# Moving the late cross-layer sums from GpSimd folds to ScalarE and VectorE, with the closing tensor-engine order rearranged

A Trainium2 kernel in raw Bass, reviewed for correctness before it was run.

## The reference

~~~python
import numpy as np
import jax
import jax.numpy as jnp
def _softmax(x, axis=-1):
    return jax.nn.softmax(x, axis=axis)
def _gelu(x):
    return jax.nn.gelu(x, approximate=True)
def _silu(x):
    return jax.nn.silu(x)
def _sigmoid(x):
    return jax.nn.sigmoid(x)
def _layernorm(x, axis=-1, eps=1e-05):
    m = jnp.mean(x, axis=axis, keepdims=True)
    v = jnp.var(x, axis=axis, keepdims=True)
    return (x - m) / jnp.sqrt(v + eps)
def _scatter_add(tgt, idx, src, axis=0):
    return tgt.at[idx].add(src)
def _segment_sum(src, seg, n):
    return jax.ops.segment_sum(src, seg, n)
kernel_name = 'mk_dlrm_tower_d1_rec_r8_147a77'
def setup_inputs(seed: int=0):
    np.random.seed(seed)
    _w = jnp.asarray
    def _rec_inputs():
        import jax
        import jax.numpy as jnp
        _tk = jax.random.key(seed)
        dense_ctx = jax.random.normal(jax.random.fold_in(_tk, 190), (512, 16), jnp.float32)
        ids = jnp.stack([jax.random.randint(jax.random.fold_in(_tk, 200 + f), (512,), 0, v, jnp.int32) for f, v in enumerate([1250, 1250, 12500, 1000, 12500, 1250, 12500, 1000, 1250, 1250, 1250, 12500, 12500, 1250, 12500, 12500])], axis=1)
        tbl_0 = 0.05 * jax.random.normal(jax.random.fold_in(_tk, 500 + 0), (1250, 256), jnp.float32)
        tbl_1 = 0.05 * jax.random.normal(jax.random.fold_in(_tk, 500 + 1), (1250, 256), jnp.float32)
        tbl_2 = 0.05 * jax.random.normal(jax.random.fold_in(_tk, 500 + 2), (12500, 256), jnp.float32)
        tbl_3 = 0.05 * jax.random.normal(jax.random.fold_in(_tk, 500 + 3), (1000, 256), jnp.float32)
        tbl_4 = 0.05 * jax.random.normal(jax.random.fold_in(_tk, 500 + 4), (12500, 256), jnp.float32)
        tbl_5 = 0.05 * jax.random.normal(jax.random.fold_in(_tk, 500 + 5), (1250, 256), jnp.float32)
        tbl_6 = 0.05 * jax.random.normal(jax.random.fold_in(_tk, 500 + 6), (12500, 256), jnp.float32)
        tbl_7 = 0.05 * jax.random.normal(jax.random.fold_in(_tk, 500 + 7), (1000, 256), jnp.float32)
        tbl_8 = 0.05 * jax.random.normal(jax.random.fold_in(_tk, 500 + 8), (1250, 256), jnp.float32)
        tbl_9 = 0.05 * jax.random.normal(jax.random.fold_in(_tk, 500 + 9), (1250, 256), jnp.float32)
        tbl_10 = 0.05 * jax.random.normal(jax.random.fold_in(_tk, 500 + 10), (1250, 256), jnp.float32)
        tbl_11 = 0.05 * jax.random.normal(jax.random.fold_in(_tk, 500 + 11), (12500, 256), jnp.float32)
        tbl_12 = 0.05 * jax.random.normal(jax.random.fold_in(_tk, 500 + 12), (12500, 256), jnp.float32)
        tbl_13 = 0.05 * jax.random.normal(jax.random.fold_in(_tk, 500 + 13), (1250, 256), jnp.float32)
        tbl_14 = 0.05 * jax.random.normal(jax.random.fold_in(_tk, 500 + 14), (12500, 256), jnp.float32)
        tbl_15 = 0.05 * jax.random.normal(jax.random.fold_in(_tk, 500 + 15), (12500, 256), jnp.float32)
        _rk = jax.random.fold_in(_tk, 7)
        W_top1 = 0.125 * jax.random.normal(jax.random.fold_in(_tk, 801), (64, 512), jnp.float32)
        W_top2 = 0.0441942 * jax.random.normal(jax.random.fold_in(_tk, 802), (512, 256), jnp.float32)
        W_top3 = 0.0625 * jax.random.normal(jax.random.fold_in(_tk, 803), (256, 1), jnp.float32)
        b_top1 = jnp.zeros((512,), jnp.float32)
        b_top2 = jnp.zeros((256,), jnp.float32)
        return (dense_ctx, ids, tbl_0, tbl_1, tbl_2, tbl_3, tbl_4, tbl_5, tbl_6, tbl_7, tbl_8, tbl_9, tbl_10, tbl_11, tbl_12, tbl_13, tbl_14, tbl_15, W_top1, b_top1, W_top2, b_top2, W_top3)
    dense_ctx, ids, tbl_0, tbl_1, tbl_2, tbl_3, tbl_4, tbl_5, tbl_6, tbl_7, tbl_8, tbl_9, tbl_10, tbl_11, tbl_12, tbl_13, tbl_14, tbl_15, W_top1, b_top1, W_top2, b_top2, W_top3 = _rec_inputs()
    def _L0_rec_setup():
        import jax, jax.numpy as jnp
        import numpy as np
        B, F, E = (512, 16, 256)
        N_LAYERS = 3
        key = jax.random.key(seed)
        k1, k2, k3 = jax.random.split(key, 3)
        x = jax.random.normal(k1, (B, F, E), dtype=jnp.float32)
        Ws = jax.random.normal(k2, (N_LAYERS, F, F * F), dtype=jnp.float32) * 0.05
        bs = jax.random.normal(k3, (N_LAYERS, F), dtype=jnp.float32) * 0.05
        return {'x': x, 'Ws': Ws, 'bs': bs}
    _L0_rec_all = _L0_rec_setup()
    _L0_rec_in = {k: v for k, v in _L0_rec_all.items() if k in ('Ws', 'bs')}
    del _L0_rec_all
    return {'dense_ctx': dense_ctx, 'ids': ids, 'tbl_0': tbl_0, 'tbl_1': tbl_1, 'tbl_2': tbl_2, 'tbl_3': tbl_3, 'tbl_4': tbl_4, 'tbl_5': tbl_5, 'tbl_6': tbl_6, 'tbl_7': tbl_7, 'tbl_8': tbl_8, 'tbl_9': tbl_9, 'tbl_10': tbl_10, 'tbl_11': tbl_11, 'tbl_12': tbl_12, 'tbl_13': tbl_13, 'tbl_14': tbl_14, 'tbl_15': tbl_15, 'W_top1': W_top1, 'b_top1': b_top1, 'W_top2': W_top2, 'b_top2': b_top2, 'W_top3': W_top3, 'L0_rec_Ws': _L0_rec_in['Ws'], 'L0_rec_bs': _L0_rec_in['bs']}
def reference(dense_ctx, ids, tbl_0, tbl_1, tbl_2, tbl_3, tbl_4, tbl_5, tbl_6, tbl_7, tbl_8, tbl_9, tbl_10, tbl_11, tbl_12, tbl_13, tbl_14, tbl_15, W_top1, b_top1, W_top2, b_top2, W_top3, L0_rec_Ws, L0_rec_bs):
    import jax
    import jax.numpy as jnp
    def _L0_rec_ref(x, Ws, bs):
        import jax, jax.numpy as jnp
        import numpy as np
        B, F, E = (512, 16, 256)
        N_LAYERS = 3
        B_, F_, E_ = x.shape
        n_layers = Ws.shape[0]
        xk = x
        outs = []
        for i in range(n_layers):
            z = jnp.einsum('bfe,bge->bfge', x, xk).reshape(B_, F_ * F_, E_)
            z = jnp.swapaxes(z, 1, 2)
            z = jnp.einsum('bcl,oc->bol', z, Ws[i]) + bs[i][None, :, None]
            z = jax.nn.relu(z)
            z = jnp.sum(z, axis=-1)
            outs.append(z)
            xk = jnp.broadcast_to(z[:, :, None], (B_, F_, E_))
        return jnp.concatenate(outs, axis=1)
    e = jnp.stack([tbl_0[ids[:, 0]], tbl_1[ids[:, 1]], tbl_2[ids[:, 2]], tbl_3[ids[:, 3]], tbl_4[ids[:, 4]], tbl_5[ids[:, 5]], tbl_6[ids[:, 6]], tbl_7[ids[:, 7]], tbl_8[ids[:, 8]], tbl_9[ids[:, 9]], tbl_10[ids[:, 10]], tbl_11[ids[:, 11]], tbl_12[ids[:, 12]], tbl_13[ids[:, 13]], tbl_14[ids[:, 14]], tbl_15[ids[:, 15]]], axis=1)
    z = _L0_rec_ref(e, L0_rec_Ws, L0_rec_bs)
    z = z.reshape(z.shape[0], -1)
    h = jnp.concatenate([z, dense_ctx], axis=1)
    h = jnp.maximum(h @ W_top1 + b_top1, 0.0)
    h = jnp.maximum(h @ W_top2 + b_top2, 0.0)
    y = h @ W_top3
    return y
_drawn_inputs = setup_inputs
def setup_inputs(seed=0):
    import zlib
    import numpy as np
    out = dict(_drawn_inputs(seed))
    spreads = {'b_top1': (0.0, 2.0), 'b_top2': (0.0, 2.0)}
    factors = {'dense_ctx': 8.0}
    for name, (base, spread) in spreads.items():
        noise = np.random.default_rng([zlib.crc32(name.encode()), seed]).standard_normal(out[name].shape)
        drawn = base * np.exp(spread * noise) if base else spread * noise
        out[name] = jnp.asarray(drawn.astype(out[name].dtype))
    for name, factor in factors.items():
        out[name] = (out[name] * factor).astype(out[name].dtype)
    return out
~~~

## The kernel before

This version passed the check below.

~~~python
from contextlib import ExitStack
import numpy as np
import concourse.bass as bass
from concourse import mybir
F32 = mybir.dt.float32
I32 = mybir.dt.int32
ACT = mybir.ActivationFunctionType
ALU = mybir.AluOpType
AX = mybir.AxisListType
B, F, E = 512, 16, 256
P = 128
GB = P // F
NT = 4
UB = NT * GB
NU = B // UB
NV = 4
EH = 64
NC = E // EH
NQ = 2
HB = UB // NQ
HC = P
CB = 2
SB = NQ * CB
NJ = 4
TR = P // NJ
PAIRS = F * (F - 1) // 2
COLS = PAIRS + F
YC = CB * COLS
NS = NU + 1
NPR = 3
H1, H2 = 512, 256
HC1, HC2 = H1 // P, H2 // P
ROWS = 96
KROWS = ROWS + F
VOCAB = [1250, 1250, 12500, 1000, 12500, 1250, 12500, 1000, 1250, 1250, 1250, 12500, 12500, 1250,
         12500, 12500]
FIRST_PAIR = {8: 0, 4: 64, 2: 96, 1: 112}
ROOT_HALF = float(np.sqrt(np.float32(0.5)))
POOL_ROWS = {0: 0, NU - 2: 6, NU - 1: 7}
STAGES = [(s, l) for s in range(NU + 1) for l in range(2) if 0 <= s - l < NU]
SPREADS = [tuple(h for h in STAGES if h[0] == s) for s in range(NU - 1)] + [(h,) for h in STAGES[-3:]]
FOLDS = [((NU - 3, 1), (0, SB)), ((NU - 2, 1), (0, SB)), ((NU - 1, 1), (2, SB))]
DVE_SUMS = [(NU - 1, 0), (NU, 1)]
ACT_SUMS = [h for h in STAGES if (h, (0, SB)) not in FOLDS and h != (NU - 4, 1)]
ACT_SUMS.insert(ACT_SUMS.index((NU - 3, 0)) + 1, (NU - 4, 1))
DVE_BLOCKS = 2
CHUNKS = [(0, 3), (3, 3), (6, 3), (9, 4), (13, 3)]
LAST = len(CHUNKS) - 1
SELECT, HIDDEN1, HIDDEN2, OUTPUT = range(4)
FIRST_PIECE = (0, 1, 1 + HC1, 1 + HC1 + HC2)
DVE_PIECES = [(3, HIDDEN2, 0), (3, HIDDEN2, 1), (LAST, HIDDEN1, 1), (LAST, HIDDEN1, 3), (LAST, HIDDEN2, 1)]
def layer_pieces(k, phase):
    return [(k, phase, c) for c in range((1, HC1, HC2, 1)[phase])]
MLP_STEPS = {
    6: layer_pieces(0, SELECT),
    7: layer_pieces(0, HIDDEN1),
    8: layer_pieces(0, HIDDEN2),
    9: layer_pieces(0, OUTPUT) + layer_pieces(1, SELECT),
    10: layer_pieces(1, HIDDEN1),
    11: layer_pieces(1, HIDDEN2),
    12: layer_pieces(1, OUTPUT) + layer_pieces(2, SELECT),
    13: layer_pieces(2, HIDDEN1),
}
def pool_rows(n):
    return POOL_ROWS.get(n, 4)
def psum_done(piece):
    _, phase, c = piece
    return FIRST_PIECE[phase] + c + 1
def sbuf_done(piece):
    k, phase, c = piece
    of = sum((layer_pieces(k, p) for p in range(4)), [])
    return sum((q in DVE_PIECES) == (piece in DVE_PIECES) for q in of[:of.index(piece) + 1])
def build(nc, table, ids, vocab, ident, mask_g, spread, sel, w0, w1l, w2l, b0row, bias,
          w1, b1, w2, b2, w3, dense, out):
    ctx = ExitStack()
    with ctx:
        def sb(name, shape, dt=F32):
            return ctx.enter_context(nc.sbuf_tensor(name, shape, dt))
        def pb(name, shape):
            return ctx.enter_context(nc.psum_tensor(name, shape, F32))
        def sem(name):
            return ctx.enter_context(nc.semaphore(name))
        ids_sb = sb("ids_sb", [P, B // GB], I32)
        vocab_sb = sb("vocab_sb", [P, 3])
        idf = sb("idf", [P, B // GB])
        idw = sb("idw", [P, B // GB])
        idx = sb("idx", [P, B // GB], I32)
        X = sb("X", [P, NV, NT, E])
        XT = sb("XT", [P, NV, NQ, NC, HC])
        PR = sb("PR", [P, 2, NQ, NC, GB, COLS])
        U = sb("U", [P, (NS + 2) * 2 * SB * F])
        zz = sb("zz", [P, NS + 1, 2 * SB])
        z2 = sb("z2", [P, NU, SB])
        zx = sb("zx", [P, 3 * SB, F])
        prod = sb("prod", [P, NPR, 2 * SB, F, F])
        ident_sb = sb("ident_sb", [P, P])
        mask_g_sb = sb("mask_g_sb", [P, F])
        spread_sb = sb("spread_sb", [P, P])
        sel_sb = sb("sel_sb", [P, 2 * NJ, TR])
        w0_sb = sb("w0_sb", [P, NC, TR])
        w1l_sb = sb("w1l_sb", [P, NC, TR])
        w2l_sb = sb("w2l_sb", [P, NC, TR])
        b0row_sb = sb("b0row_sb", [1, TR])
        minus_half = sb("minus_half", [1, CB * F])
        bias_sb = sb("bias_sb", [P, 3])
        floor_sb = sb("floor_sb", [P, 3])
        lifted_sb = sb("lifted_sb", [P, 3])
        bias2 = sb("bias2", [P, 1])
        w1_sb = sb("w1_sb", [KROWS, H1])
        b1_sb = sb("b1_sb", [P, HC1])
        w2_sb = sb("w2_sb", [P, HC1, H2])
        b2_sb = sb("b2_sb", [P, HC2])
        w3_sb = sb("w3_sb", [P, HC2])
        H = sb("H", [KROWS, B])
        h1 = sb("h1", [P, HC1, B])
        h2 = sb("h2", [P, HC2, B])
        y_sb = sb("y_sb", [1, B])
        T = pb("T", [P, 2, NQ, NC, HC])
        Y = pb("Y", [P, 2, 512])
        YD = pb("YD", [P, 512])
        ZB = pb("ZB", [P, 512])
        zb = ZB[:, 0:2 * SB * F].rearrange("q (b g) -> q b g", g=F)
        zb_last = Y[:, 0, 0:SB * F].rearrange("q (b g) -> q b g", g=F)
        mask_g_ps = ZB[:, P:P + F]
        ids_in = sem("ids_in")
        vocab_in = sem("vocab_in")
        ident_in = sem("ident_in")
        bias_in = sem("bias_in")
        spread_in = sem("spread_in")
        consts_in = sem("consts_in")
        weights_in = sem("weights_in")
        dense_in = sem("dense_in")
        index_ready = sem("index_ready")
        dve_step = sem("dve_step")
        bias2_ready = sem("bias2_ready")
        minus_half_ready = sem("minus_half_ready")
        gathered = [[sem(f"gathered{v}{q}") for q in range(NQ)] for v in range(NV)]
        transposed = sem("transposed")
        xt_ready = sem("xt_ready")
        squared = sem("squared")
        dve_products = sem("dve_products")
        pool_products = sem("pool_products")
        u_ready = sem("u_ready")
        u_read = sem("u_read")
        y_ready = sem("y_ready")
        z0_ready = sem("z0_ready")
        mask_ready = sem("mask_ready")
        zx_ready = sem("zx_ready")
        zb_ready = sem("zb_ready")
        prod_ready = sem("prod_ready")
        act_summed = sem("act_summed")
        dve_summed = sem("dve_summed")
        pool_step = sem("pool_step")
        folded = sem("folded")
        fold_summed = sem("fold_summed")
        mlp_psum = [sem(f"mlp_psum{k}") for k in range(len(CHUNKS))]
        mlp_sbuf = [sem(f"mlp_sbuf{k}") for k in range(len(CHUNKS))]
        mlp_dve = [sem(f"mlp_dve{k}") for k in range(len(CHUNKS))]
        stored = sem("stored")
        def wait(eng, s, value):
            if value > 0:
                eng.wait_ge(s, value)
        def halves_filled(n):
            return NQ * (n + 1)
        def dve_done(n, h=NQ - 1):
            return n + 1 if n < NU - 1 else NU + h
        def pool_done(n, h=NQ - 1):
            return n if n < NU - 1 else NU - 1 + h
        def blocks(halves):
            return SB * halves[0][1], SB * (halves[-1][1] + 1)
        def spread_of(half):
            return [k for k, halves in enumerate(SPREADS) if half in halves][0]
        def zx_of(halves):
            b0, b1 = blocks(halves)
            return zx[:, 2 * SB:3 * SB, :] if halves[0][0] == NU else zx[:, b0:b1, :]
        def zb_of(halves):
            b0, b1 = blocks(halves)
            return zb_last if halves[0][0] == NU else zb[:, b0:b1, :]
        def outer_done(half):
            return STAGES.index(half) + 1
        def wait_sums(eng, half):
            if half in ACT_SUMS:
                eng.wait_ge(act_summed, ACT_SUMS.index(half) + 1)
            if half in DVE_SUMS:
                eng.wait_ge(dve_summed, DVE_SUMS.index(half) + 1)
            for k, (h, _) in enumerate(FOLDS):
                if h == half:
                    eng.wait_ge(fold_summed, k + 1)
        def sum_to(half):
            s, l = half
            return zz[:, s + 1, SB:2 * SB] if l == 0 else z2[:, s - 1, :]
        def stage_u(s):
            return U[:, s * P:(s + 1) * P].rearrange("q (b f) -> q b f", f=F)
        def samples(k):
            u0, nu = CHUNKS[k]
            return slice(u0 * UB, (u0 + nu) * UB)
        def width(k):
            return CHUNKS[k][1] * UB
        T_bank = [[T[:, p, q, :, :].rearrange("q c n -> q (c n)") for q in range(NQ)]
                  for p in range(2)]
        def piece_psum(piece):
            k, phase, c = piece
            w = width(k)
            step = [q for q in MLP_STEPS.values() if piece in q]
            if step:
                at = P + w * step[0].index(piece)
                tile = YD[:, at:at + w]
            elif phase == SELECT:
                tile = YD[:, P:P + w] if k < LAST else YD[:, 2 * P:2 * P + w]
            elif phase == HIDDEN1 and k < LAST:
                tile = T_bank[1][c // 2][:, w * (c % 2):w * (c % 2 + 1)]
            elif phase == HIDDEN1:
                tile = (Y[:, 0, 0:w], Y[:, 1, 0:w], T_bank[1][0][:, 0:w], T_bank[1][1][:, 0:w])[c]
            elif phase == HIDDEN2:
                tile = T_bank[0][c][:, 0:w]
            else:
                tile = Y[:, 0, 0:w] if k == LAST else YD[:, 3 * P:3 * P + w]
            return tile[0:ROWS, :] if phase == SELECT else tile[0:1, :] if phase == OUTPUT else tile
        def bank_done(piece):
            k, phase, c = piece
            return (k, phase, c // 2 * 2 + 1) if (k, phase) == (LAST - 1, HIDDEN1) else piece
        def wait_sbuf(eng, piece):
            eng.wait_ge((mlp_dve if piece in DVE_PIECES else mlp_sbuf)[piece[0]], sbuf_done(piece))
        def piece_sbuf(piece):
            k, phase, c = piece
            if phase in (SELECT, OUTPUT):
                return H[0:ROWS, samples(k)] if phase == SELECT else y_sb[:, samples(k)]
            return (h1 if phase == HIDDEN1 else h2)[:, c, samples(k)]
        def piece_bias(piece):
            _, phase, c = piece
            return (b1_sb if phase == HIDDEN1 else b2_sb)[:, c:c + 1]
        block = ctx.enter_context(nc.Block())
        @block.sync
        def _(sp):
            sp.dma_start(ids_sb[:], ids).then_inc(ids_in, 16)
            sp.dma_start(ident_sb[:], ident).then_inc(ident_in, 16)
            sp.dma_start(bias_sb[:], bias).then_inc(bias_in, 16)
            for tile, src in ((w1l_sb, w1l), (w2l_sb, w2l), (w0_sb, w0), (mask_g_sb, mask_g),
                              (b0row_sb, b0row)):
                sp.dma_start(tile[:], src).then_inc(consts_in, 16)
            sp.wait_ge(xt_ready, 1)
            sp.dma_start(spread_sb[:], spread).then_inc(spread_in, 16)
            sp.wait_ge(xt_ready, 2 * NQ)
            for tile, src in ((sel_sb, sel), (w1_sb, w1), (b1_sb, b1), (w2_sb, w2), (b2_sb, b2),
                              (w3_sb, w3)):
                sp.dma_start(tile[:], src).then_inc(weights_in, 16)
            sp.dma_start(H[ROWS:KROWS, :], dense).then_inc(dense_in, 16)
            for k in range(len(CHUNKS)):
                wait_sbuf(sp, (k, OUTPUT, 0))
            sp.dma_start(out, y_sb[:]).then_inc(stored, 16)
            sp.wait_ge(stored, 16)
        def multiply(eng, pr, x0, x1, rect):
            h, f0, f1 = rect
            first = FIRST_PAIR[h]
            pr = pr[:, :, first:first + F // 2 * h].rearrange("q n (k f g) -> q n k f g", f=h, g=h)
            if (f0, f1) == (0, h):
                pr = pr.rearrange("q n k f g -> q n k (f g)")
            else:
                pr = pr[:, :, 0, f0:f1, :]
            x0 = x0.rearrange("q (n f x) -> q n f x", f=2 * h, x=1)[:, :, f0:f1, :]
            x1 = x1.rearrange("q (n x g) -> q n x g", g=2 * h, x=1)[:, :, :, h:2 * h]
            shape = [P, x0.shape[1], f1 - f0, h]
            return eng.tensor_tensor(pr, x0.broadcast_to(shape), x1.broadcast_to(shape), ALU.mult)
        def views(n, qs):
            if len(qs) == NQ:
                return (PR[:, n % 2, :, :, :, :].rearrange("q h c b s -> q (h c b) s"),
                        T[:, n % 2, :, :, :].rearrange("q h c n -> q (h c n)"),
                        XT[:, n % NV, :, :, :].rearrange("q h c n -> q (h c n)"))
            h = qs[0]
            return (PR[:, n % 2, h, :, :, :].rearrange("q c b s -> q (c b) s"),
                    T[:, n % 2, h, :, :].rearrange("q c n -> q (c n)"),
                    XT[:, n % NV, h, :, :].rearrange("q c n -> q (c n)"))
        @block.gpsimd
        def _(pool):
            def gather(n):
                wait(pool, transposed, halves_filled(n - NV))
                for g in range(NT):
                    pool.indirect_dma_start(
                        out=X[:, n % NV, g, :], out_offset=None, in_=table,
                        in_offset=bass.IndirectOffsetOnAxis(
                            ap=idx[:, NT * n + g:NT * n + g + 1], axis=0),
                    ).then_inc(gathered[n % NV][g // 2], 16)
            pool.wait_ge(index_ready, 1)
            gather(0)
            pool.wait_ge(index_ready, 2)
            gather(1)
            gather(2)
            for n in range(1, NU):
                wait(pool, y_ready, 2 * (n - 1))
                for qs in ([[0], [1]] if n == NU - 1 else [[0, 1]]):
                    pool.wait_ge(xt_ready, NQ * n + qs[-1] + 1)
                    pr, _, x = views(n, qs)
                    multiply(nc.gpsimd, pr, x, x, (8, 0, pool_rows(n))).then_inc(pool_products, 1)
                if n < NU - 2:
                    gather(n + 2)
            pool.wait_ge(bias_in, 16)
            step = 0
            for (s, l), (b0, b1) in FOLDS:
                pool.wait_ge(prod_ready, outer_done((s, l)))
                q = prod[:, s % NPR, SB * l + b0:SB * l + b1, :, :].rearrange("q b f g -> q b (f g)")
                pool.tensor_scalar(q, q, bias_sb[:, l + 1:l + 2], 0.0, ALU.add, ALU.max)\
                    .then_inc(pool_step, 1)
                step += 1
                pool.wait_ge(pool_step, step)
                pool.tensor_tensor(q[:, :, 0:P], q[:, :, 0:P], q[:, :, P:2 * P], ALU.add)\
                    .then_inc(pool_step, 1)
                step += 1
                pool.wait_ge(pool_step, step)
                pool.tensor_tensor(q[:, :, 0:P // 2], q[:, :, 0:P // 2], q[:, :, P // 2:P], ALU.add)\
                    .then_inc(folded, 1)
        @block.scalar
        def _(act):
            def fill(n, qs=(0, 1)):
                act.wait_ge(transposed, NQ * n + qs[-1] + 1)
                wait(act, dve_products, dve_done(n - NV))
                wait(act, pool_products, pool_done(n - NV))
                wait(act, u_ready, n - NV + 1)
                _, t, x = views(n, qs)
                act.activation(x, t, ACT.Copy).then_inc(xt_ready, len(qs))
            def square(n):
                wait(act, y_ready, 2 * (n - 1))
                act.wait_ge(xt_ready, halves_filled(n))
                pr, _, x = views(n, (0, 1))
                act.activation(pr[:, :, PAIRS:COLS], x.rearrange("q (n f) -> q n f", f=F), ACT.Square,
                               scale=ROOT_HALF).then_inc(squared, 1)
            def read_u(n):
                act.wait_ge(u_ready, n + 1)
                at = n * P
                act.activation(U[:, at:at + 3 * P].rearrange("q (k w) -> q k w", k=2)[:, :, 0:SB * F],
                               YD[:, 0:P].rearrange("q (k w) -> q k w", k=2), ACT.Copy)\
                    .then_inc(u_read, 1)
            def sum_y(n, h):
                act.wait_ge(y_ready, 2 * n + h + 1)
                for b in range(CB):
                    y = Y[:, h, b * COLS:(b + 1) * COLS]
                    k = CB * h + b
                    last = act.activation(y, y, ACT.Relu, bias=bias2[:], scale=2.0,
                                          accum_out=zz[:, n, k:k + 1])
                last.then_inc(z0_ready, 1)
            def sum_prod(half, part=None):
                s, l = half
                mine = range(SB - DVE_BLOCKS if half in DVE_SUMS or half == (NU - 1, 1) else SB)
                act.wait_ge(prod_ready, outer_done(half))
                for b in part or mine:
                    q = prod[:, s % NPR, SB * l + b, :, :]
                    last = act.activation(q, q, ACT.Relu, bias=bias_sb[:, l + 1:l + 2],
                                          accum_out=sum_to(half)[:, b:b + 1])
                if b == mine[-1]:
                    last.then_inc(act_summed, 1)
            def evacuate(piece):
                k, phase, c = piece
                act.wait_ge(mlp_psum[k], psum_done(bank_done(piece)))
                if phase in (SELECT, OUTPUT):
                    ins = act.activation(piece_sbuf(piece), piece_psum(piece), ACT.Copy)
                else:
                    ins = act.activation(piece_sbuf(piece), piece_psum(piece), ACT.Relu,
                                         bias=piece_bias(piece))
                ins.then_inc(mlp_sbuf[k], 1)
            act.dma_start(vocab_sb[:], vocab).then_inc(vocab_in, 16)
            fill(0, (0,))
            fill(0, (1,))
            act.wait_ge(bias_in, 16)
            act.wait_ge(bias2_ready, 1)
            for n in range(NU - 1):
                if n == 0:
                    fill(1)
                if n >= 1:
                    read_u(n - 1)
                if n == 7:
                    act.wait_ge(weights_in, 16 * 6)
                for piece in MLP_STEPS.get(n - 1, []):
                    evacuate(piece)
                if n >= 1:
                    sum_y(n - 1, 0)
                square(n)
                if n >= 1:
                    sum_y(n - 1, 1)
                if n >= 1:
                    fill(n + 1)
                for half in STAGES:
                    if half[0] == n - 2 and half != (NU - 4, 1):
                        sum_prod(half)
            square(NU - 1)
            read_u(NU - 2)
            sum_y(NU - 2, 0)
            sum_prod((NU - 3, 0))
            sum_y(NU - 2, 1)
            sum_prod((NU - 4, 1))
            sum_y(NU - 1, 0)
            sum_prod((NU - 2, 0), [0, 1])
            sum_y(NU - 1, 1)
            sum_prod((NU - 2, 0), [2])
            read_u(NU - 1)
            sum_prod((NU - 2, 0), [3])
            evacuate((3, SELECT, 0))
            sum_prod((NU - 1, 0))
            evacuate((2, HIDDEN2, 0))
            for piece in layer_pieces(3, HIDDEN1):
                evacuate(piece)
            evacuate((2, HIDDEN2, 1))
            evacuate((2, OUTPUT, 0))
            sum_prod((NU - 1, 1))
            sum_prod((NU, 1))
            evacuate((LAST, SELECT, 0))
            evacuate((LAST, HIDDEN1, 0))
            evacuate((LAST, HIDDEN1, 2))
            evacuate((3, OUTPUT, 0))
            evacuate((LAST, HIDDEN2, 0))
            evacuate((LAST, OUTPUT, 0))
        @block.vector
        def _(dve):
            chain = [0]
            def link(ins):
                chain[0] += 1
                ins.then_inc(dve_step, 1)
                dve.wait_ge(dve_step, chain[0])
            dve.wait_ge(ids_in, 16)
            dve.wait_ge(vocab_in, 16)
            for cols in (slice(0, NT), slice(NT, B // GB)):
                link(dve.tensor_scalar(idw[:, cols], ids_sb[:, cols], 0.0, vocab_sb[:, 0:1], ALU.is_lt,
                                       ALU.mult))
                link(dve.scalar_tensor_tensor(out=idf[:, cols], in0=idw[:, cols],
                                              scalar=vocab_sb[:, 1:2], in1=ids_sb[:, cols],
                                              op0=ALU.add, op1=ALU.add))
                dve.tensor_scalar(idx[:, cols], idf[:, cols], vocab_sb[:, 1:2], vocab_sb[:, 2:3],
                                  ALU.max, ALU.min).then_inc(index_ready, 1)
            dve.memset(minus_half[:], -0.5).then_inc(minus_half_ready, 1)
            link(dve.memset(zz[:, 0, SB:2 * SB], 0.0))
            dve.wait_ge(bias_in, 16)
            dve.tensor_scalar(bias2[:], bias_sb[:, 0:1], 2.0, None, ALU.mult)\
                .then_inc(bias2_ready, 1)
            link(dve.tensor_scalar(floor_sb[:], bias_sb[:], -1.0, None, ALU.mult))
            link(dve.tensor_scalar(lifted_sb[:], bias_sb[:], float(F * F), None, ALU.mult))
            def spread_z(halves):
                s = halves[0][0]
                b0, b1 = blocks(halves)
                nb = b1 - b0
                if (s, 0) in halves:
                    dve.wait_ge(z0_ready, 2 * (s + 1))
                if (s, 1) in halves:
                    wait_sums(dve, (s - 1, 0))
                wait(dve, zb_ready, SPREADS.index(halves))
                dve.tensor_tensor(
                    zx_of(halves),
                    zz[:, s, b0:b1].rearrange("q (b x) -> q b x", x=1).broadcast_to([P, nb, F]),
                    mask_g_ps.rearrange("q (x g) -> q x g", x=1).broadcast_to([P, nb, F]),
                    ALU.mult).then_inc(zx_ready, 1)
            def outer(halves):
                s = halves[0][0]
                b0, b1 = blocks(halves)
                nb = b1 - b0
                for half in STAGES:
                    if half[0] == s - NPR:
                        wait_sums(dve, half)
                dve.wait_ge(zb_ready, spread_of(halves[0]) + 1)
                dve.wait_ge(u_read, min(s + 1, NU))
                spread_b0 = blocks(SPREADS[spread_of(halves[0])])[0]
                z = zb_of(SPREADS[spread_of(halves[0])])[:, b0 - spread_b0:b1 - spread_b0, :]
                dve.tensor_tensor(
                    prod[:, s % NPR, b0:b1, :, :],
                    stage_u(s)[:, b0:b1, :].rearrange("q b (f x) -> q b f x", x=1)
                    .broadcast_to([P, nb, F, F]),
                    z.rearrange("q b (x g) -> q b x g", x=1)
                    .broadcast_to([P, nb, F, F]), ALU.mult).then_inc(prod_ready, len(halves))
            def sum_prod(half):
                s, l = half
                dve.wait_ge(prod_ready, outer_done(half))
                for b in range(SB - DVE_BLOCKS, SB):
                    q = prod[:, s % NPR, SB * l + b, :, :].rearrange("q f g -> q (f g)")
                    last = dve.tensor_scalar(q, q, floor_sb[:, l + 1:l + 2], lifted_sb[:, l + 1:l + 2],
                                             ALU.max, ALU.add, accum_out=sum_to(half)[:, b:b + 1])
                last.then_inc(dve_summed, 1)
            def sum_fold(k):
                (s, l), (b0, b1) = FOLDS[k]
                dve.wait_ge(folded, k + 1)
                q = prod[:, s % NPR, SB * l + b0:SB * l + b1, :, :].rearrange("q b f g -> q b (f g)")
                dve.tensor_reduce(sum_to((s, l))[:, b0:b1], q[:, :, 0:P // 2], axis=AX.X, op=ALU.add)\
                    .then_inc(fold_summed, 1)
            def products(n, qs, rect):
                pr, t, x = views(n, qs)
                return multiply(nc.vector, pr, t, x, rect)
            for n in range(NU):
                wait(dve, y_ready, 2 * (n - 1))
                left = [(8, pool_rows(n), 8)] if pool_rows(n) < 8 else []
                if n == 0:
                    for q in range(NQ):
                        dve.wait_ge(xt_ready, q + 1)
                        for rect in [(4, 0, 4)] + left + [(2, 0, 2), (1, 0, 1)]:
                            last = products(n, [q], rect)
                    last.then_inc(dve_products, 1)
                elif n < NU - 1:
                    dve.wait_ge(xt_ready, halves_filled(n))
                    for rect in left:
                        products(n, [0, 1], rect)
                    if n == 2:
                        dve.wait_ge(mask_ready, 1)
                    if n >= 2:
                        spread_z(SPREADS[n - 2])
                    products(n, [0, 1], (4, 0, 4))
                    if n >= 2:
                        outer(SPREADS[n - 2])
                    products(n, [0, 1], (2, 0, 2))
                    products(n, [0, 1], (1, 0, 1)).then_inc(dve_products, 1)
                else:
                    dve.wait_ge(xt_ready, halves_filled(n))
                    for rect in left + [(4, 0, 4)]:
                        products(n, [0], rect)
                    spread_z(SPREADS[n - 2])
                    products(n, [0], (2, 0, 2))
                    products(n, [0], (1, 0, 1)).then_inc(dve_products, 1)
                    outer([(n - 2, 0)])
                    outer([(n - 2, 1)])
                    for rect in left + [(4, 0, 4)]:
                        products(n, [1], rect)
                    spread_z(SPREADS[n - 1])
                    products(n, [1], (2, 0, 2))
                    products(n, [1], (1, 0, 1)).then_inc(dve_products, 1)
            def evacuate(piece):
                dve.wait_ge(mlp_psum[piece[0]], psum_done(bank_done(piece)))
                dve.tensor_scalar(piece_sbuf(piece), piece_psum(piece), piece_bias(piece), 0.0,
                                  ALU.add, ALU.max).then_inc(mlp_dve[piece[0]], 1)
            outer([(NU - 2, 0)])
            outer([(NU - 2, 1)])
            sum_fold(0)
            spread_z(SPREADS[NU - 1])
            outer([(NU - 1, 0)])
            spread_z(SPREADS[NU])
            sum_prod((NU - 1, 0))
            spread_z(SPREADS[NU + 1])
            outer([(NU - 1, 1)])
            outer([(NU, 1)])
            sum_prod((NU, 1))
            sum_fold(1)
            sum_fold(2)
            dve.wait_ge(weights_in, 16 * 6)
            evacuate((3, HIDDEN2, 0))
            evacuate((LAST, HIDDEN1, 1))
            evacuate((LAST, HIDDEN1, 3))
            evacuate((3, HIDDEN2, 1))
            evacuate((LAST, HIDDEN2, 1))
        @block.tensor
        def _(pe):
            def transpose(n):
                wait(pe, xt_ready, halves_filled(n - 2))
                wait(pe, dve_products, dve_done(n - 2))
                for h in range(NQ):
                    pe.wait_ge(gathered[n % NV][h], 32 * (n // NV + 1))
                    for c in range(NC):
                        last = pe.transpose(
                            T[:, n % 2, h, c, :],
                            X[:, n % NV, 2 * h:2 * h + 2, :].rearrange("q g (e c) -> q c (g e)", c=NC)
                            [:, c, :], ident_sb[:])
                    last.then_inc(transposed, 1)
            def layer_u(n):
                pe.wait_ge(xt_ready, halves_filled(n))
                wait(pe, u_read, n)
                if n == 6:
                    pe.wait_ge(weights_in, 16 * 6)
                    pe.wait_ge(dense_in, 16)
                for done in MLP_STEPS.get(n - 1, []):
                    wait_sbuf(pe, done)
                for piece in MLP_STEPS.get(n, []):
                    tower(piece)
                for l, w in enumerate((w1l_sb, w2l_sb)):
                    for c in range(NC):
                        for j in range(NJ):
                            last = pe.matmul(
                                YD[TR * j:TR * j + TR, SB * F * l:SB * F * (l + 1)], w[:, c, :],
                                XT[:, n % NV, :, c, CB * F * j:CB * F * (j + 1)],
                                start=c == 0, stop=c == NC - 1)
                last.then_inc(u_ready, 1)
            def contract(n, h):
                pe.wait_ge(dve_products, dve_done(n, h))
                wait(pe, pool_products, pool_done(n, h))
                pe.wait_ge(squared, n + 1)
                wait(pe, z0_ready, 2 * (n - 1) + h + 1)
                for c in range(NC):
                    for j in range(NJ):
                        pe.matmul(
                            Y[TR * j:TR * j + TR, h, 0:YC], w0_sb[:, c, :],
                            PR[:, n % 2, h, c, CB * j:CB * (j + 1), :].rearrange("q b s -> q (b s)"),
                            start=c == 0, stop=False)
                for j in range(NJ):
                    out_d = Y[TR * j:TR * j + TR, h, 0:YC].rearrange("q (b s) -> q b s", b=CB)
                    last = pe.matmul(out_d[:, :, PAIRS:COLS], b0row_sb[:],
                                     minus_half[:].rearrange("q (b f) -> q b f", b=CB),
                                     start=False, stop=True)
                last.then_inc(y_ready, 1)
            def spread_rows(k):
                halves = SPREADS[k]
                pe.wait_ge(zx_ready, k + 1)
                if halves[0][0] == NU:
                    pe.wait_ge(z0_ready, 2 * NU)
                elif k >= 1:
                    pe.wait_ge(prod_ready, outer_done(SPREADS[k - 1][-1]))
                pe.matmul(zb_of(halves), spread_sb[:], zx_of(halves), start=True, stop=True)\
                    .then_inc(zb_ready, 1)
            def select(k, l, n0, n1):
                if l == 0:
                    pe.wait_ge(z0_ready, 2 * n1)
                elif l == 1:
                    wait_sums(pe, (n1 - 1, 0))
                else:
                    for half in STAGES:
                        if half[1] == 1 and max(n0, n1 - 4) < half[0] <= n1:
                            wait_sums(pe, half)
                src = (zz[:, n0:n1, 0:SB], zz[:, n0 + 1:n1 + 1, SB:2 * SB], z2[:, n0:n1, :])[l]
                to = piece_psum((k, SELECT, 0))
                u0 = CHUNKS[k][0]
                to = to[TR * l:TR * (l + 1), (n0 - u0) * UB:(n1 - u0) * UB]\
                    .rearrange("q (m s b) -> q m s b", s=UB // (NQ * CB), b=CB)
                for j in range(NJ):
                    for h in range(2):
                        last = pe.matmul(to[:, :, 4 * h + j, :], sel_sb[:, 2 * j + h, :],
                                         src.rearrange("q n (d b) -> q n d b", b=CB),
                                         start=True, stop=True)
                return last
            def tower(piece):
                k, phase, c = piece
                to = piece_psum(piece)
                cols = samples(k)
                if phase == SELECT:
                    for l in range(3):
                        last = select(k, l, CHUNKS[k][0], sum(CHUNKS[k]))
                elif phase == HIDDEN1:
                    wait_sbuf(pe, (k, SELECT, 0))
                    last = pe.matmul(to, w1_sb[:, c * P:(c + 1) * P], H[:, cols], start=True, stop=True)
                elif phase == HIDDEN2:
                    for q in range(HC1):
                        wait_sbuf(pe, (k, HIDDEN1, q))
                        last = pe.matmul(to, w2_sb[:, q, c * P:(c + 1) * P], h1[:, q, cols],
                                         start=q == 0, stop=q == HC1 - 1)
                else:
                    for q in range(HC2):
                        wait_sbuf(pe, (k, HIDDEN2, q))
                        last = pe.matmul(to, w3_sb[:, q:q + 1], h2[:, q, cols], start=q == 0,
                                         stop=q == HC2 - 1)
                last.then_inc(mlp_psum[k], 1)
            pe.wait_ge(ident_in, 16)
            for _ in range(10):
                pe.matmul(ZB[:, 2 * P:3 * P], ident_sb[:], ident_sb[:], start=True, stop=True)
            transpose(0)
            pe.wait_ge(consts_in, 16 * 5)
            pe.wait_ge(minus_half_ready, 1)
            transpose(1)
            for n in range(NU):
                if n >= 1:
                    contract(n - 1, 0)
                if n == 1:
                    pe.matmul(mask_g_ps, ident_sb[:], mask_g_sb[:], start=True, stop=True)\
                        .then_inc(mask_ready, 1)
                if n == 2:
                    pe.wait_ge(spread_in, 16)
                if n >= 2:
                    spread_rows(n - 2)
                if n >= 1:
                    contract(n - 1, 1)
                if 1 <= n < NU - 1:
                    transpose(n + 1)
                if n < NU - 1:
                    layer_u(n)
            contract(NU - 1, 0)
            spread_rows(NU - 2)
            contract(NU - 1, 1)
            layer_u(NU - 1)
            spread_rows(NU - 1)
            pe.wait_ge(u_read, NU)
            tower((3, SELECT, 0))
            tower((2, HIDDEN2, 0))
            spread_rows(NU)
            for piece in layer_pieces(3, HIDDEN1):
                tower(piece)
            spread_rows(NU + 1)
            tower((2, HIDDEN2, 1))
            tower((2, OUTPUT, 0))
            wait_sbuf(pe, (2, OUTPUT, 0))
            u0 = CHUNKS[LAST][0]
            select(LAST, 0, u0, NU)
            select(LAST, 1, u0, NU)
            select(LAST, 2, u0, NU - 2)
            tower((3, HIDDEN2, 0))
            select(LAST, 2, NU - 2, NU).then_inc(mlp_psum[LAST], 1)
            for piece in layer_pieces(LAST, HIDDEN1):
                tower(piece)
            tower((3, HIDDEN2, 1))
            for piece in layer_pieces(LAST, HIDDEN2):
                wait_sbuf(pe, (3, HIDDEN2, piece[2]))
                tower(piece)
            tower((3, OUTPUT, 0))
            tower((LAST, OUTPUT, 0))
def layout(inputs):
    f32 = np.float32
    a = {k: np.asarray(v) for k, v in inputs.items()}
    p = np.arange(P)
    first = np.concatenate([[0], np.cumsum(VOCAB)[:-1]])
    vocab = np.stack([np.tile(v, GB) for v in (np.array(VOCAB), first, first + np.array(VOCAB) - 1)],
                     axis=1).astype(f32)
    def stationary(l):
        w = np.zeros((2, EH, NC, 2, F), f32)
        for h in range(2):
            w[h, :, :, h, :] = a["L0_rec_Ws"][l].T.reshape(EH, NC, F)
        return w.reshape(P, NC, TR)
    group = p // F
    sel = np.zeros((P, 2 * NJ, TR), f32)
    sel[p, group, p % F] = 1
    bs = a["L0_rec_bs"]
    w1 = np.zeros((KROWS, H1), f32)
    for l in range(3):
        w1[TR * l:TR * l + F] = a["W_top1"][F * l:F * l + F]
    w1[ROWS:] = a["W_top1"][3 * F:]
    return {
        "table": np.concatenate([a[f"tbl_{f}"] for f in range(F)], axis=0),
        "ids": a["ids"].reshape(B // GB, P).T, "vocab": vocab,
        "ident": np.eye(P, dtype=f32),
        "mask_g": (p[:, None] % F == np.arange(F)).astype(f32),
        "spread": (group[:, None] == group[None, :]).astype(f32),
        "sel": sel,
        "w0": stationary(0), "w1l": stationary(1), "w2l": stationary(2),
        "b0row": np.tile(bs[0], 2)[None, :],
        "bias": np.stack([np.tile(b, P // F) for b in bs], axis=1),
        "w1": w1, "b1": a["b_top1"].reshape(H1 // P, P).T,
        "w2": a["W_top2"].reshape(H1 // P, P, H2).transpose(1, 0, 2),
        "b2": a["b_top2"].reshape(H2 // P, P).T,
        "w3": a["W_top3"].reshape(H2 // P, P).T,
        "dense": a["dense_ctx"].T,
    }
def kernel(**inputs):
    import concourse.bacc as bacc
    from concourse.bass_utils import run_bass_kernel_spmd
    nc = bacc.Bacc("TRN2", target_bir_lowering=False, num_devices=1)
    arrays, args = {}, {}
    for name, v in layout(inputs).items():
        v = np.ascontiguousarray(v)
        arrays[f"in_{name}"] = v
        args[name] = nc.dram_tensor(f"in_{name}", v.shape, mybir.dt.from_np(v.dtype),
                                    kind="ExternalInput").ap()
    out = nc.dram_tensor("out_0", (1, B), F32, kind="ExternalOutput").ap()
    build(nc, out=out, **args)
    r = run_bass_kernel_spmd(nc, [arrays], core_ids=[0])
    return r.results[0]["out_0"].reshape(B, 1)
~~~

## The change

The change removes the GpSimd fold path that reduced the `prod` blocks of three late stage halves, along with its three semaphores. ScalarE now sums all of `(13,1)`, while `(14,1)` and `(15,1)` are split two blocks each between ScalarE and VectorE, as `(15,0)` and `(16,1)` already were. `ACT_SUMS` and `DVE_SUMS` are reordered to follow the new issue order. The tensor engine runs its remaining spread matmuls and the chunk 2 second layer before chunk 3's select, so that the select's later operands do not hold up the recurrence.

~~~diff
--- before.py
+++ after.py
@@ -38,12 +38,12 @@
 ROOT_HALF = float(np.sqrt(np.float32(0.5)))
 POOL_ROWS = {0: 0, NU - 2: 6, NU - 1: 7}
 STAGES = [(s, l) for s in range(NU + 1) for l in range(2) if 0 <= s - l < NU]
 SPREADS = [tuple(h for h in STAGES if h[0] == s) for s in range(NU - 1)] + [(h,) for h in STAGES[-3:]]
-FOLDS = [((NU - 3, 1), (0, SB)), ((NU - 2, 1), (0, SB)), ((NU - 1, 1), (2, SB))]
-DVE_SUMS = [(NU - 1, 0), (NU, 1)]
-ACT_SUMS = [h for h in STAGES if (h, (0, SB)) not in FOLDS and h != (NU - 4, 1)]
+DVE_SUMS = [(NU - 2, 1), (NU - 1, 0), (NU, 1), (NU - 1, 1)]
+ACT_SUMS = [h for h in STAGES if h != (NU - 4, 1)]
 ACT_SUMS.insert(ACT_SUMS.index((NU - 3, 0)) + 1, (NU - 4, 1))
+ACT_SUMS[-6:] = [(NU - 2, 0), (NU - 1, 0), (NU - 3, 1), (NU - 2, 1), (NU - 1, 1), (NU, 1)]
 DVE_BLOCKS = 2
 CHUNKS = [(0, 3), (3, 3), (6, 3), (9, 4), (13, 3)]
 LAST = len(CHUNKS) - 1
 SELECT, HIDDEN1, HIDDEN2, OUTPUT = range(4)
@@ -149,11 +149,8 @@
         zb_ready = sem("zb_ready")
         prod_ready = sem("prod_ready")
         act_summed = sem("act_summed")
         dve_summed = sem("dve_summed")
-        pool_step = sem("pool_step")
-        folded = sem("folded")
-        fold_summed = sem("fold_summed")
         mlp_psum = [sem(f"mlp_psum{k}") for k in range(len(CHUNKS))]
         mlp_sbuf = [sem(f"mlp_sbuf{k}") for k in range(len(CHUNKS))]
         mlp_dve = [sem(f"mlp_dve{k}") for k in range(len(CHUNKS))]
         stored = sem("stored")
@@ -182,11 +179,8 @@
             if half in ACT_SUMS:
                 eng.wait_ge(act_summed, ACT_SUMS.index(half) + 1)
             if half in DVE_SUMS:
                 eng.wait_ge(dve_summed, DVE_SUMS.index(half) + 1)
-            for k, (h, _) in enumerate(FOLDS):
-                if h == half:
-                    eng.wait_ge(fold_summed, k + 1)
         def sum_to(half):
             s, l = half
             return zz[:, s + 1, SB:2 * SB] if l == 0 else z2[:, s - 1, :]
         def stage_u(s):
@@ -292,23 +286,8 @@
                     pr, _, x = views(n, qs)
                     multiply(nc.gpsimd, pr, x, x, (8, 0, pool_rows(n))).then_inc(pool_products, 1)
                 if n < NU - 2:
                     gather(n + 2)
-            pool.wait_ge(bias_in, 16)
-            step = 0
-            for (s, l), (b0, b1) in FOLDS:
-                pool.wait_ge(prod_ready, outer_done((s, l)))
-                q = prod[:, s % NPR, SB * l + b0:SB * l + b1, :, :].rearrange("q b f g -> q b (f g)")
-                pool.tensor_scalar(q, q, bias_sb[:, l + 1:l + 2], 0.0, ALU.add, ALU.max)\
-                    .then_inc(pool_step, 1)
-                step += 1
-                pool.wait_ge(pool_step, step)
-                pool.tensor_tensor(q[:, :, 0:P], q[:, :, 0:P], q[:, :, P:2 * P], ALU.add)\
-                    .then_inc(pool_step, 1)
-                step += 1
-                pool.wait_ge(pool_step, step)
-                pool.tensor_tensor(q[:, :, 0:P // 2], q[:, :, 0:P // 2], q[:, :, P // 2:P], ALU.add)\
-                    .then_inc(folded, 1)
         @block.scalar
         def _(act):
             def fill(n, qs=(0, 1)):
                 act.wait_ge(transposed, NQ * n + qs[-1] + 1)
@@ -338,9 +317,9 @@
                                           accum_out=zz[:, n, k:k + 1])
                 last.then_inc(z0_ready, 1)
             def sum_prod(half, part=None):
                 s, l = half
-                mine = range(SB - DVE_BLOCKS if half in DVE_SUMS or half == (NU - 1, 1) else SB)
+                mine = range(SB - DVE_BLOCKS if half in DVE_SUMS else SB)
                 act.wait_ge(prod_ready, outer_done(half))
                 for b in part or mine:
                     q = prod[:, s % NPR, SB * l + b, :, :]
                     last = act.activation(q, q, ACT.Relu, bias=bias_sb[:, l + 1:l + 2],
@@ -391,10 +370,13 @@
             sum_y(NU - 1, 1)
             sum_prod((NU - 2, 0), [2])
             read_u(NU - 1)
             sum_prod((NU - 2, 0), [3])
+            sum_prod((NU - 3, 1), [0, 1])
+            sum_prod((NU - 1, 0))
+            sum_prod((NU - 3, 1), [2, 3])
             evacuate((3, SELECT, 0))
-            sum_prod((NU - 1, 0))
+            sum_prod((NU - 2, 1))
             evacuate((2, HIDDEN2, 0))
             for piece in layer_pieces(3, HIDDEN1):
                 evacuate(piece)
             evacuate((2, HIDDEN2, 1))
@@ -469,14 +451,8 @@
                     q = prod[:, s % NPR, SB * l + b, :, :].rearrange("q f g -> q (f g)")
                     last = dve.tensor_scalar(q, q, floor_sb[:, l + 1:l + 2], lifted_sb[:, l + 1:l + 2],
                                              ALU.max, ALU.add, accum_out=sum_to(half)[:, b:b + 1])
                 last.then_inc(dve_summed, 1)
-            def sum_fold(k):
-                (s, l), (b0, b1) = FOLDS[k]
-                dve.wait_ge(folded, k + 1)
-                q = prod[:, s % NPR, SB * l + b0:SB * l + b1, :, :].rearrange("q b f g -> q b (f g)")
-                dve.tensor_reduce(sum_to((s, l))[:, b0:b1], q[:, :, 0:P // 2], axis=AX.X, op=ALU.add)\
-                    .then_inc(fold_summed, 1)
             def products(n, qs, rect):
                 pr, t, x = views(n, qs)
                 return multiply(nc.vector, pr, t, x, rect)
             for n in range(NU):
@@ -520,19 +496,18 @@
                 dve.tensor_scalar(piece_sbuf(piece), piece_psum(piece), piece_bias(piece), 0.0,
                                   ALU.add, ALU.max).then_inc(mlp_dve[piece[0]], 1)
             outer([(NU - 2, 0)])
             outer([(NU - 2, 1)])
-            sum_fold(0)
+            sum_prod((NU - 2, 1))
             spread_z(SPREADS[NU - 1])
             outer([(NU - 1, 0)])
             spread_z(SPREADS[NU])
             sum_prod((NU - 1, 0))
             spread_z(SPREADS[NU + 1])
             outer([(NU - 1, 1)])
             outer([(NU, 1)])
             sum_prod((NU, 1))
-            sum_fold(1)
-            sum_fold(2)
+            sum_prod((NU - 1, 1))
             dve.wait_ge(weights_in, 16 * 6)
             evacuate((3, HIDDEN2, 0))
             evacuate((LAST, HIDDEN1, 1))
             evacuate((LAST, HIDDEN1, 3))
@@ -664,15 +639,15 @@
             contract(NU - 1, 1)
             layer_u(NU - 1)
             spread_rows(NU - 1)
             pe.wait_ge(u_read, NU)
-            tower((3, SELECT, 0))
             tower((2, HIDDEN2, 0))
             spread_rows(NU)
+            tower((2, HIDDEN2, 1))
+            spread_rows(NU + 1)
+            tower((3, SELECT, 0))
             for piece in layer_pieces(3, HIDDEN1):
                 tower(piece)
-            spread_rows(NU + 1)
-            tower((2, HIDDEN2, 1))
             tower((2, OUTPUT, 0))
             wait_sbuf(pe, (2, OUTPUT, 0))
             u0 = CHUNKS[LAST][0]
             select(LAST, 0, u0, NU)
~~~

## The check

The check is the build for the chip, then a run in the instruction-level simulator with its race detector on. The run must end, and the outputs must be finite and agree with the reference within bounds. The ways it can end:

A. it passes
B. a data race: two accesses to the same memory (SBUF, PSUM or DRAM) that nothing orders, a PSUM bank conflict among them
C. a semaphore race: a wait that different increments can meet, or an increment or clear that is not ordered with a wait and can change what the wait sees
D. deadlock or hang: instructions wait on each other for ever, whether the build finds the cycle, the simulator stops, or the run times out
E. NaN or inf turns up in an output or on the way
F. wrong values: finite, but they differ from the reference by more than the check allows
G. a read of memory that was never written or still holds another tile's data, or an access out of bounds
H. the build refuses the kernel: no space, an operand or instruction that the hardware rules do not allow, or a check of the builder such as low-precision accumulation
I. the chip stops the program with an error

## The review, before the run

Constants: NU=16, SB=4, NPR=3, and `STAGES` has 32 halves.

**Semaphore order against issue order (highest risk).** `wait_sums` turns a list index into a count, so both lists must match program order.
- After the slice assignment, the `ACT_SUMS` tail is (12,0)=24, (13,0)=25, (12,1)=26, (14,0)=27, (15,0)=28, (13,1)=29, (14,1)=30, (15,1)=31, (16,1)=32. The replaced six entries are the same set as before.
- ScalarE finishes them in exactly that order. `(13,1)` is split around `(15,0)`, but `if b == mine[-1]` increments only at block 3, in the `[2, 3]` call.
- No half is summed twice: the main loop stops at stage 12 and skips (12,1).
- VectorE calls (14,1), (15,0), (16,1), (15,1), the order of `DVE_SUMS`. `spread_z(SPREADS[NU + 1])` now waits `dve_summed` ≥ 2, and both increments precede it.

**Block coverage.** Halves in `DVE_SUMS` give ScalarE `range(2)` and VectorE blocks 2 and 3. (13,1) and (14,0) are not listed, so ScalarE sums all four blocks. The `prod`, `zz` and `z2` bytes are disjoint between the engines.

**Reuse of `prod` (slot s % 3).**
- `outer([(NU, 1)])` overwrites slot 1, blocks 4–7, which (13,1) used. It waits for the sums of stage 13, now `act_summed` ≥ 29, which comes after block 3 of (13,1).
- Stage 15 over stage 12 waits for count 26. Slots 2 and 0 are not rewritten after stages 14 and 15.

**Deadlock around the moved select.**
- `tower((3, SELECT, 0))` needs (10..13,1), so `act_summed` ≥ 29. ScalarE reaches 29 before it blocks in `evacuate((3, SELECT, 0))`.
- Count 28 needs `prod_ready` ≥ 30, from `outer([(NU - 1, 0)])`. That needs `zb_ready` ≥ 16, from `spread_rows(NU - 1)`, and `u_read` 16, both issued earlier.
- `spread_rows(NU)` needs `zx_ready` 17 and `prod_ready` 30. `spread_rows(NU + 1)` needs `zx_ready` 18, which needs count 28 and VectorE's own 2. Neither depends on the select's evacuation.
- ScalarE's (14,1) sum comes after that evacuation. Its only consumer is `select(LAST, 2, u0, NU - 2)`, which is later.
- `outer([(NU, 1)])` needs `zb_ready` 18 and count 29, both reachable. The chain closes without a cycle.

**PSUM banks.**
- Chunk 2's second layer uses `T_bank[0][0]` and `T_bank[0][1]`. Their last readers are `fill(14)` and VectorE's `products(14)`. They are covered by `xt_ready` ≥ 32 in `layer_u(15)` and `dve_products` ≥ 17 in `contract(15, 1)`. Those waits also clear `T_bank[1]` for chunk 3's first layer.
- The select's YD columns 128–255 come after `wait_ge(u_read, NU)`.
- `(2, OUTPUT)` also writes YD. It waits for `(2, HIDDEN2, 1)`, which ScalarE evacuates after the select, so the two do not collide.
- The earlier `spread_rows(NU + 1)` writes bank 0 of Y. `z0_ready` ≥ 32 covers ScalarE's reads there. The bank's next write, `(LAST, HIDDEN1, 0)`, follows count 32 and so follows VectorE's read.
- ZB: `spread_rows(NU)` waits for `spread_z(SPREADS[NU])` and `outer((15,0))`. The next mask read waits `zb_ready` 17.

**MLP counters.** `mlp_psum[2]` still rises select, four first-layer, two second-layer, output. `mlp_psum[3]` and `mlp_sbuf` also keep their per-chunk order.

**Final select.** `select(LAST, 2, NU - 2, NU)` waits `act_summed` 31 and 32 and `dve_summed` 4 and 3. All of them come before any wait on chunk LAST.

**Removed names.** No `FOLDS`, `folded`, `fold_summed` or `pool_step` reference remains. GpSimd's product and gather work is untouched.

**Numerics.** VectorE's `max(-b)` sum with `256·b` was already used for l=0 and l=1, and `floor_sb` and `lifted_sb` are linked before use. No output block is left unwritten.

Least trusted place: the select's wait on (13,1) combined with ScalarE's in-order block on `(3, SELECT, 0)`. The counts above clear it.

A 92%, B 2%, C 1%, D 3%, E 0.3%, F 1%, G 0.3%, H 0.3%, I 0.1%.

Forecast: A

## The result

The version passed the check. It also gave the right result on a Trainium2 chip.

## An earlier try

An earlier version of this change read memory that it had not written, or went out of bounds:

~~~text
RuntimeError: Attempt to read data for sbuf tensor z2 (id: 16) accessed memory that's partially uninitialized
~~~

From that version to this one:

~~~diff
--- before.py
+++ after.py
@@ -42,7 +42,7 @@
 DVE_SUMS = [(NU - 2, 1), (NU - 1, 0), (NU, 1), (NU - 1, 1)]
 ACT_SUMS = [h for h in STAGES if h != (NU - 4, 1)]
 ACT_SUMS.insert(ACT_SUMS.index((NU - 3, 0)) + 1, (NU - 4, 1))
-ACT_SUMS[-6:] = [(NU - 2, 0), (NU - 3, 1), (NU - 1, 0), (NU - 2, 1), (NU - 1, 1), (NU, 1)]
+ACT_SUMS[-6:] = [(NU - 2, 0), (NU - 1, 0), (NU - 3, 1), (NU - 2, 1), (NU - 1, 1), (NU, 1)]
 DVE_BLOCKS = 2
 CHUNKS = [(0, 3), (3, 3), (6, 3), (9, 4), (13, 3)]
 LAST = len(CHUNKS) - 1
@@ -640,13 +640,13 @@
             layer_u(NU - 1)
             spread_rows(NU - 1)
             pe.wait_ge(u_read, NU)
-            tower((3, SELECT, 0))
             tower((2, HIDDEN2, 0))
             spread_rows(NU)
+            tower((2, HIDDEN2, 1))
+            spread_rows(NU + 1)
+            tower((3, SELECT, 0))
             for piece in layer_pieces(3, HIDDEN1):
                 tower(piece)
-            spread_rows(NU + 1)
-            tower((2, HIDDEN2, 1))
             tower((2, OUTPUT, 0))
             wait_sbuf(pe, (2, OUTPUT, 0))
             u0 = CHUNKS[LAST][0]
~~~

## Why

The risk in this change is that one counter, `act_summed`, stands for many sums. `wait_sums` waits for `ACT_SUMS.index(half) + 1`. That count guarantees ScalarE's share of the half only if the half stands in the list no earlier than its place in the order in which ScalarE increments.

**The earlier try shows the slip.** Its tail began `(NU - 2, 0), (NU - 3, 1), (NU - 1, 0)`, which gave (14,0)=27, (13,1)=28 and (15,0)=29. The diff between the two versions does not touch ScalarE's code. ScalarE sums blocks 0 and 1 of (13,1), then all its blocks of (15,0), then blocks 2 and 3 of (13,1). Only `if b == mine[-1]` increments, so the 28th increment belonged to (15,0).

Chunk 3 covers units 9 to 12. Its `select` for l=2 waits for halves (10,1) to (13,1) and reads `z2[:, n0:n1, :]`, that is `z2[:, 9:13, :]`. `sum_to((13, 1))` is `z2[:, 12, :]`. At count 28 its columns 2 and 3 were still unwritten, which fits the printed error on `z2`.

**What holds now.** The tail begins `(NU - 2, 0), (NU - 1, 0), (NU - 3, 1)`, so (15,0)=28 and (13,1)=29, which is program order. The same count guards the reuse of `prod`: `outer([(NU, 1)])` overwrites slot 1 and waits for the sums of stage 13.

**The tensor-engine order.** The fix also moved `tower((3, SELECT, 0))` behind `spread_rows(NU + 1)`. By reading, either half of the fix would have closed this read.
- With the old list and the new order, `spread_rows(NU + 1)` needs `zx_ready` 18. That needs `wait_sums` on (15,0), formerly count 29, by which time (13,1) was complete.
- With the new list and the old order, the select itself waits for 29.

No run of either half alone is shown.

**No cycle.** On ScalarE, `evacuate((3, SELECT, 0))` stands after counts 28 and 29. On the tensor engine, the select stands after `spread_rows(NU + 1)`, which needs count 28, `dve_summed` 2, VectorE's earlier work and `z0_ready` 32, whose `sum_y` calls stand earlier on ScalarE. Count 28 needs `outer([(NU - 1, 0)])`, fed by `spread_rows(NU - 1)`, which is issued earlier. ScalarE's share of (14,1) comes after the evacuation, but the first wait for its count is in the later `select(LAST, 2, u0, NU - 2)`.

**VectorE's own count.** `DVE_SUMS` matches the call order (14,1), (15,0), (16,1), (15,1). `spread_z(SPREADS[NU + 1])` reads zz columns that VectorE itself wrote. Had (15,0) stood first, its wait of 1 would already have been met by (14,1), and that read would have had no completion wait (not run). The Trainium skill's page "VectorE: DVE Perf Modes" says the pipeline drain does not make such a same-engine read safe.

**Split sums.** ScalarE takes blocks 0 and 1 of every half in `DVE_SUMS`, and VectorE takes 2 and 3. (13,1) is not in `DVE_SUMS`, so `mine[-1]` is 3 and only the `[2, 3]` call increments.

**PSUM.** Chunk 2's second layer now runs before chunk 3's select but uses `T_bank[0]`, while the select uses YD. `(2, OUTPUT, 0)` also lies in YD, but chunk 3's first layer waits for the select's evacuation before it.

The evidence does not settle which half of the fix was needed. The error text names the tensor and not the reading instruction; the select is found by reading.

## On a chip

This version also gave the right result on a Trainium2 chip, as the result states, but nothing shown says how many runs or input sets that covers. The Trainium skill's page "PSUM — Partial Sum Buffer" says colliding reads near the edge of an overlap can return wrong data without an error being raised. One right chip result does not by itself show that every bank is ordered; here that rests on the waits in the code.

## The review in hindsight

The forecast was right. The deciding step was the first: "`wait_sums` turns a list index into a count, so both lists must match program order." It was followed by real counts, (15,0)=28 and (13,1)=29, and by the remark that `(13,1)` is split around `(15,0)` and increments only at block 3. That is exactly where the earlier try failed, with those two entries swapped.

The place named as least trusted, "the select's wait on (13,1) combined with ScalarE's in-order block on `(3, SELECT, 0)`", was the right one. By reading, the earlier failure was a read of unwritten `z2` columns through that wait.

The review treated the moved select mainly as a deadlock question. It did not note that placing it after `spread_rows(NU + 1)` also puts it behind the wait on (15,0), which would have covered the read even with the old list. That does not affect the verdict.

## What to carry to other kernels

Where a list index is turned into a semaphore count, compare the list with the order in which the producing engine reaches its increments, and redo this whenever a sum is moved or split around another. A split piece of work takes its place in the count from the part that increments, which here is its last part. Then look at what the earliest consumer reads at that count: in the earlier try, a swap of two neighbouring entries let a consumer read columns not yet written.
